# Tree embedding, linear-attention layers, iterated gated feed-forward, decoder, mixture of experts

A Trainium2 kernel in raw Bass, and a series of changes to it. Each change is traced through the code, then its result is given.

The kernel builds embeddings with one-hot matmuls, runs four attention layers, iterates a gated feed-forward block, and ends with a decoder and eight experts. The feed-forward loop makes 30 trips over four 256-column groups, so it has 120 slots plus three ending slots. In it `pe` multiplies and transposes, `act` applies Tanh, Silu and Square, `dve` adds, reduces and scales, and `pool` raises the sums to the power in `minus_half`. PSUM banks 0 to 3 hold the products of `f_gate`, and banks 4 to 7 hold the transposed state of each group. Each engine runs its own queue, and counting semaphores such as `f_gate_ready`, `f_squared`, `f_scaled` and `f_turned` order the engines against each other.

## The inputs

The reference program's inputs, by name, type and shape:

~~~text
x: int32 [1, 2048]
L0_tok_leaf_ids: int32 [2048, 8]
L0_tok_op_ids: int32 [2048, 7]
L0_tok_comp_emb: float32 [256, 64]
L0_tok_op_emb: float32 [64, 64]
L0_tok_W_bin: float32 [192, 64]
L0_tok_b_bin: float32 [64]
L0_tok_gamma: float32 [64]
L0_tok_beta: float32 [64]
L0_attn_Wq: float32 [4, 64, 64]
L0_attn_Wk: float32 [4, 64, 64]
L0_attn_Wv: float32 [4, 64, 64]
L0_attn_Wo: float32 [4, 64, 64]
L0_attn_bo: float32 [4, 64]
L0_attn_g1: float32 [4, 64]
L0_attn_b1: float32 [4, 64]
L0_attn_W1: float32 [4, 64, 256]
L0_attn_bf1: float32 [4, 256]
L0_attn_W2: float32 [4, 256, 64]
L0_attn_bf2: float32 [4, 64]
L0_attn_g2: float32 [4, 64]
L0_attn_b2: float32 [4, 64]
L0_ffn_ln_w: float32 [64]
L0_ffn_ln_b: float32 [64]
L0_ffn_W: float32 [64, 64]
L0_ffn_b: float32 [64]
L1_attn_w_qkv: float32 [64, 192]
L1_attn_w_proj: float32 [64, 64]
L1_attn_b_proj: float32 [64]
L1_attn_slopes: float32 [8]
L1_ffn_gamma: float32 [64]
L1_ffn_beta: float32 [64]
L1_ffn_Wr: float32 [64, 8]
L1_ffn_br: float32 [8]
L1_ffn_W1: float32 [8, 64, 128]
L1_ffn_b1: float32 [8, 128]
L1_ffn_W2: float32 [8, 128, 64]
L1_ffn_b2: float32 [8, 64]
~~~

## The kernel

This version passes the check below. Parts that the changes do not touch are left out, as marked.

~~~python
from contextlib import ExitStack
import concourse.bass as bass
from concourse import mybir
import numpy as np
P = 128
D = 64
S = 2048
HALVES = 2
COLS = S // HALVES
CH = 512
NCH = COLS // CH
NB = COLS // P
NG = 4
GC = COLS // NG
NT = S // P
HEADS = 8
DH = D // HEADS
LAYERS = 4
FF = 256
ITERS = 30
E = 8
HID = 128
LEAVES = 8
SLOTS = 16
EPS = 1e-5
NORM_GAIN = 100.0
HOT_BUFS = 4
# ... lines 28 to 31 left out
ALU = mybir.AluOpType
ACT = mybir.ActivationFunctionType
AX = mybir.AxisListType
WEIGHTS = [
# ... lines 36 to 43 left out
CONSTS = [
# ... lines 45 to 48 left out
LAYER_A = [("wqv", 2 * P), ("wk", P), ("wo", D), ("g1", 1), ("b1", 1), ("bo", 1)]
LAYER_B = [("w1", HALVES * FF), ("w2", 2 * D), ("bf1", 2), ("bf2", 1), ("g2", 1), ("b2", 1)]
def offsets(table):
    out, at = {}, 0
    for name, width in table:
        out[name] = (at, width)
        at += width
    return out, at
W_AT, W_N = offsets(WEIGHTS)
C_AT, C_N = offsets(CONSTS)
A_AT, A_N = offsets(LAYER_A)
B_AT, B_N = offsets(LAYER_B)
LATE = W_AT["dec_q"][0]
def build(nc, token_idx, id_table, weights, consts, layer_a, layer_b, out):
    ctx = ExitStack()
    with ctx:
        def sb(name, shape, dt=F32):
            return ctx.enter_context(nc.sbuf_tensor(name, shape, dt))
        def sem(name):
            return ctx.enter_context(nc.semaphore(name))
# ... lines 69 to 72 left out
        def W(name):
            at, n = W_AT[name]
            return wt[:, at:at + n]
        def C(name):
            at, n = C_AT[name]
            return ct[:, at:at + n]
        def A(name):
            at, n = A_AT[name]
            return la[:, at:at + n]
        def B(name):
            at, n = B_AT[name]
            return lb[:, at:at + n]
        def big(name):
            return sb(name, [P, COLS])
        def chunk(t, c):
            return t[:, c * CH:(c + 1) * CH]
        def group(t, g):
            return t[:, g * GC:(g + 1) * GC]
        ps = ctx.enter_context(nc.psum_tensor("ps", [P, 8, CH], F32))
# ... lines 92 to 118 left out
        def view(k, inner=None):
            t = space[:, k, :]
            return t if inner is None else t.rearrange("p (n w) -> p n w", w=inner)
# ... lines 122 to 142 left out
        q_T = view(6)
        k_part = sb("k_part", [P, 2])
        k_own = sb("k_own", [P, 1])
        k_neg = sb("k_neg", [P, 1])
        k_sums = sb("k_sums", [P, 2])
        k_half = sb("k_half", [P, 1])
        k_inv = sb("k_inv", [P, 1])
        ctx_T = sb("ctx_T", [P, D])
        mix = sb("mix", [P, P])
        act_h = sb("act_h", [P, 4, CH])
        f_state = view(0)
        f_tanh = view(1)
        f_mid = view(2)
        f_gate = view(4)
        f_wt = sb("f_wt", [P, P])
        f_w = sb("f_w", [P, P])
        f_sumsq = sb("f_sumsq", [P, NG, 4])
        f_rstd_sb = sb("f_rstd_sb", [P, NG, 4])
        minus_half = sb("minus_half", [P, 4])
        f_squares = sb("f_squares", [P, NT, D + 1])
        f_tok = view(5)
        f_c = sb("f_c", [P, 1])
        f_c_gain = sb("f_c_gain", [P, 1])
        dq = view(0)
        dk = view(1)
        dqd = view(2)
        q_heads = sb("q_heads", [P, 2, HALVES, HEADS, 2 * P])
        kd_tok = view(3, D)
        dv_tok = view(4, D)
        pick_b = sb("pick_b", [P, E * P], BF16)
        slope_neg = sb("slope_neg", [P, 1])
# ... lines 174 to 252 left out
        k_total = sem("k_total")
        ctx_ready = sem("ctx_ready")
        ctx_masked = sem("ctx_masked")
        mix_ps = sem("mix_ps")
        mix_ready = sem("mix_ready")
        attn_ready = sem("attn_ready")
        up_ready = sem("up_ready")
        gelu_ready = sem("gelu_ready")
        down_ready = sem("down_ready")
        f_state_ready = sem("f_state_ready")
        f_tanh_ready = sem("f_tanh_ready")
        f_mid_ready = sem("f_mid_ready")
        f_gate_ready = sem("f_gate_ready")
        f_squared = sem("f_squared")
        f_rstd = sem("f_rstd")
        f_centred = sem("f_centred")
        f_mapped = sem("f_mapped")
        f_summed = sem("f_summed")
        f_scaled = sem("f_scaled")
        f_turned = sem("f_turned")
        pool_order = sem("pool_order")
        d_qk_ps = sem("d_qk_ps")
        d_kv_ps = sem("d_kv_ps")
        d_q_ready = sem("d_q_ready")
        d_k_ready = sem("d_k_ready")
        d_kv_ready = sem("d_kv_ready")
        d_heads_ready = sem("d_heads_ready")
        d_upd_ps = sem("d_upd_ps")
        d_state_ready = sem("d_state_ready")
        d_scores = sem("d_scores")
        d_scored = sem("d_scored")
        d_block_out = sem("d_block_out")
# ... lines 285 to 302 left out
            def __init__(self, eng, s):
                self.eng, self.s, self.n, self.loop = eng, s, 0, None
            def did(self, ins):
                ins.then_inc(self.s, 1)
                self.n += 1
            def wait(self):
                n = self.n
                if self.loop is not None:
                    i, base, per = self.loop
                    n = i * per + n
                self.eng.wait_ge(self.s, n)
            def enter(self, i, per):
                self.loop = (i, self.n, per)
            def leave(self, count):
                _, base, per = self.loop
                assert self.n - base == per, self.n - base
                self.n = base + per * count
                self.loop = None
        UNITS = [(1, k, c) for k in range(4) for c in range(NCH)] \
            + [(2, k, c) for k in range(2) for c in range(NCH)] + [(3, 0, c) for c in range(NCH)]
        OP_SLOT = {1: LEAVES, 2: LEAVES + 4, 3: LEAVES + 6}
        KEEP_SLOT = SLOTS - 1
        LEAF_STEPS = [(n, half) for n, u in enumerate(UNITS) if u[0] == 1 for half in range(HALVES)]
        UPPER = [(n, half) for n, u in enumerate(UNITS) if u[0] > 1 for half in range(HALVES)]
        STEPS = len(LEAF_STEPS) + len(UPPER) // 3
        UPPER_FROM = len(LEAF_STEPS) // HALVES
        def sources(step):
            if step < len(LEAF_STEPS):
                n, half = LEAF_STEPS[step]
                _, k, c = UNITS[n]
                return [(slot, half, c) for slot in (2 * k, 2 * k + 1, OP_SLOT[1] + k)]
            q = 3 * (step - len(LEAF_STEPS))
            return [(OP_SLOT[UNITS[n][0]] + UNITS[n][1], half, UNITS[n][2]) for n, half in UPPER[q:q + 3]]
        def steps_for(n):
            return HALVES * (n + 1) if n < UPPER_FROM else len(LEAF_STEPS) + (HALVES * (n - UPPER_FROM) + 1) // 3 + 1
        def hot_row(n, half, row):
            if n < UPPER_FROM:
                return onehot[:, (HALVES * n + half) % HOT_BUFS, row, :]
            return upper_hot[:, HALVES * (n - UPPER_FROM) + half, :]
        def bank(n):
            return ps[:, n, :]
        SUM_BANKS = 3
        def sum_bank(n):
            return bank((3, 4, 7)[n % SUM_BANKS])
        def centred(g):
            return ps[:, g, 0:GC]
        def mapped(g):
            return ps[:, (g + NG - 1) % NG, GC:2 * GC]
        def runs(s, back, ending, t):
            return back > t if ending else not (isinstance(s, int) and s < back)
        block = ctx.enter_context(nc.Block())
        @block.sync
        def _(sp):
            sp.dma_start(idx[:, :], token_idx).then_inc(idx_in, 16)
            sp.dma_start(wt[:, 0:LATE], weights[:, 0:LATE]).then_inc(weights_in, 16)
            sp.dma_start(la[:, :], layer_a[0]).then_inc(layer_a_in, 16)
            sp.dma_start(lb[:, :], layer_b[0]).then_inc(layer_b_in, 16)
            sp.dma_start(wt[:, LATE:W_N], weights[:, LATE:W_N]).then_inc(late_weights_in, 16)
            for i in range(1, LAYERS):
                sp.wait_ge(attn_ready, i * NCH)
                sp.wait_ge(ln_in, i * 2 * NCH + NCH)
                sp.dma_start(la[:, :], layer_a[i]).then_inc(layer_a_in, 16)
                sp.wait_ge(down_ready, i * 8)
# ... lines 366 to 373 left out
        def _(pool):
# ... lines 375 to 388 left out
            with pool.Fori(0, ITERS) as i:
                for g in range(NG):
                    pool.wait_ge(f_summed, i * NG + (g + 1))
                    nc.gpsimd.tensor_tensor(f_rstd_sb[:, g, :], f_sumsq[:, g, :], minus_half[:, :], ALU.pow).then_inc(f_rstd, 1)
        @block.tensor
        def _(pe):
            def mm(o, l, r, start=True, stop=True, **kw):
                return nc.tensor.matmul(o, l, r, start=start, stop=stop, **kw)
            pe.wait_ge(weights_in, 16)
            pe.wait_ge(consts_in, 16)
            for k, name in enumerate(("wo_T", "wl_T", "wr_T")):
                mm(bank(0)[:, k * P:(k + 1) * P], W(name), C("center"))
            mm(bank(1)[:, 0:1], C("center"), W("tok_b")).then_inc(pe_prep, 1)
            pe.wait_ge(vec_prep, 1)
            for k in range(2):
# ... lines 404 to 418 left out
            def spread(g):
                if g >= 1:
                    pe.wait_ge(ids_wide_sb, g)
                for b, (slot, half, c) in enumerate(sources(g)):
                    last = mm(bank(b), ident_b[:, half * SLOTS + slot:half * SLOTS + slot + 1].broadcast_to([P, P]), chunk(ids_T, c))
                last.then_inc(ids_wide_ps, 1)
            def passes(n):
                level = UNITS[n][0]
                out = []
                if level == 1:
                    out = [(part[:, v, side * D:(side + 1) * D], 2 * side + v)
                           for part in (leaf_hi, leaf_mid, leaf_lo) for side in range(2) for v in range(2)]
                return out + [(op_hm[:, :], 4), (op_lo[:, :], 4)]
            def gather(n, some, ending):
                for q, (part, row) in enumerate(some):
                    for half in range(HALVES):
                        last = mm(sum_bank(n)[half * D:(half + 1) * D, :], part, hot_row(n, half, row),
                                  UNITS[n][0] == 1 and not ending and q == 0, ending and q == len(some) - 1,
                                  skip_group_check=True)
                        if ending and q == len(some) - 1:
                            last.then_inc(rows_summed, 1)
            def variance(n):
                pe.wait_ge(tree_sq, n + 1)
                mm(bank(5 + n % 2), C("mean"), squares[:, (n % 2) * CH:(n % 2 + 1) * CH]).then_inc(tree_var, 1)
# ... lines 443 to 469 left out
            def centre(n, c):
                pe.wait_ge(ln_in, n * NCH + (c + 1))
                mm(bank(c), C("center"), chunk(x, c)).then_inc(ln_centered, 1)
            def mean_square(n, c):
                pe.wait_ge(ln_squared, n * NCH + (c + 1))
                mm(bank(2 + c), C("mean"), chunk(squares, c)).then_inc(ln_var, 1)
            def ln(n):
                for c in range(NCH):
                    centre(n, c)
                for c in range(NCH):
                    mean_square(n, c)
            ln(0)
            ln(1)
            with pe.Fori(0, LAYERS) as i:
# ... lines 484 to 500 left out
                def turn_queries(c):
                    pe.wait_ge(q_normed, i * NCH + (c + 1))
                    for j in range(4 * c, 4 * c + 4):
                        last = nc.tensor.transpose(ps[:, 4 + c, (j % 4) * P:(j % 4 + 1) * P],
                                                   q_n[:, 2 * j:2 * j + 2, :].rearrange("p h d -> p (h d)"), C("ident"))
                    last.then_inc(q_turned, 1)
# ... lines 507 to 521 left out
                mm(ps[0:D, 2, 0:D], ctx_T[:, :], A("wo"))
                mm(ps[D:P, 2, 0:D], ctx_T[:, :], A("wo")).then_inc(mix_ps, 1)
                turn_queries(1)
                pe.wait_ge(mix_ready, i + 1)
# ... lines 526 to 531 left out
                def up(u):
                    c, half, m = ups[u]
                    if u % 4 == 0:
                        pe.wait_ge(hn_ready, i * 2 * NCH + (NCH + c + 1))
                    if u >= 4:
                        pe.wait_ge(gelu_ready, i * len(ups) + (u - 3))
                    mm(bank(4 + u % 4), B("w1")[:, (half * 2 + m) * P:(half * 2 + m + 1) * P], chunk(hn, c)).then_inc(up_ready, 1)
                def down_pair(u):
                    pe.wait_ge(gelu_ready, i * len(ups) + (u + 2))
                    for v in (u, u + 1):
                        c, half, m = ups[v]
                        last = mm(ps[half * D:(half + 1) * D, c, :], B("w2")[:, m * D:(m + 1) * D], act_h[:, v % 4, :],
                                  m == 0, m == 1)
                        last.then_inc(down_ready, 1)
                for u in (0, 2, 4, 6):
                    up(u)
                    up(u + 1)
                    if u == 4:
                        down_pair(0)
                        down_pair(2)
                centre(i * 2 + 3, 0)
                down_pair(4)
                down_pair(6)
                mean_square(i * 2 + 3, 0)
                centre(i * 2 + 3, 1)
                mean_square(i * 2 + 3, 1)
            N9 = 1 + 2 * LAYERS
            for g in range(NG):
                pe.wait_ge(f_state_ready, g // 2 + 1)
                mm(bank(4 + g)[:, 0:GC], C("ident"), group(f_state, g)).then_inc(f_turned, 1)
            def slot(s, t, ending=False):
                if runs(s, 1, ending, t):
                    g = (t - 1) % NG
                    pe.wait_ge(f_gate_ready, s)
                    for k in range(2):
                        j = 2 * g + k
                        last = mm(centred(g)[:, k * P:(k + 1) * P], f_gate[:, j * P:(j + 1) * P], C("center"))
                    last.then_inc(f_centred, 1)
                    if runs(s, 2, ending, t):
                        pe.wait_ge(f_squared, s - 1)
                    for k in range(2):
                        j = 2 * g + k
                        last = mm(mapped(g)[:, k * P:(k + 1) * P], f_gate[:, j * P:(j + 1) * P], f_w[:, :])
                    last.then_inc(f_mapped, 1)
                if runs(s, 3, ending, t):
                    g = (t - 3) % NG
                    pe.wait_ge(f_scaled, s - 2)
                    for k in range(2):
                        j = 2 * g + k
                        last = nc.tensor.transpose(bank(4 + g)[:, k * P:(k + 1) * P], f_tok[:, j * P:(j + 1) * P], C("ident"))
                    last.then_inc(f_turned, 1)
            for t in range(NG):
                slot(t, t)
            with pe.Fori(1, ITERS) as i:
                for t in range(NG):
                    slot(i * NG + t, t)
            for t in range(3):
                slot(ITERS * NG + t, t, True)
            ln(N9 + 1)
            pe.wait_ge(late_weights_in, 16)
            for c in range(NCH):
                pe.wait_ge(hn_ready, 2 * LAYERS * NCH + (c + 1))
                mm(bank(c), W("dec_q"), chunk(hn, c)).then_inc(d_qk_ps, 1)
                for j in range(4 * c, 4 * c + 4):
                    last = mm(ps[:, 4 + j // 2, (j % 2) * 2 * P:(j % 2 + 1) * 2 * P], hn[:, j * P:(j + 1) * P], W("dec_kv"))
                    if j % 2 == 1:
                        last.then_inc(d_kv_ps, 1)
# ... lines 599 to 601 left out
            for n in range(NT):
                mm(ps[0:D, 4 + n // 8, (n % 8) * D:(n % 8 + 1) * D], kd_tok[:, n, :], dv_tok[:, n, :])
                last = mm(ps[D:P, 4 + n // 8, (n % 8) * D:(n % 8 + 1) * D], kd_tok[:, n, :], dv_tok[:, n, :])
            last.then_inc(d_upd_ps, 1)
            score_units = [(j, g, half) for j in range(NB) for g in range(2) for half in range(HALVES)]
            def score(u):
                j, g, half = score_units[u]
                quarter = j // 2
                if u % 8 < 4:
                    pe.wait_ge(d_heads_ready, quarter * HALVES * HEADS + (u % 8 + 1) * 4)
                if u >= 4:
                    pe.wait_ge(d_scored, u - 3)
                rhs = q_heads[:, quarter % 2, half, 4 * g:4 * g + 4, (j % 2) * P:(j % 2 + 1) * P]
                mm(bank(u % 4), dk[:, j * P:(j + 1) * P], rhs).then_inc(d_scores, 1)
# ... lines 616 to 650 left out
            def up(u):
                e, c, half = units[u]
                if u >= 4:
                    pe.wait_ge(m_gelu, u - 3)
                mm(bank(u % 4), W("moe_w1")[:, (half * E + e) * P:(half * E + e + 1) * P], chunk(xn, c)).then_inc(m_up, 1)
# ... lines 656 to 685 left out
        def _(act):
            order = Order(act, act_order)
            A_ = nc.scalar.activation
# ... lines 689 to 694 left out
            order.wait()
            A_(tab_rstd[:, :], tab_rstd[:, :], ACT.Exp, scale=-0.5).then_inc(act_prep, 1)
            act.wait_ge(pe_prep, 4)
            act.wait_ge(vec_prep, 3)
            A_(ids_T[0:HALVES * SLOTS, :], ps[:, 3, :].bitcast(BF16)[0:HALVES * SLOTS, :], ACT.Copy).then_inc(act_prep, 1)
            def widen(g):
                act.wait_ge(ids_wide_ps, g + 1)
                if g >= 2:
                    act.wait_ge(onehot_ready, g - 1)
                A_(ids_wide[:, g % 2, :, :], ps[:, 0:3, :], ACT.Copy).then_inc(ids_wide_sb, 1)
            def root_mean(n):
                act.wait_ge(rows_summed, HALVES * (n + 1))
                if n >= 2:
                    act.wait_ge(tree_var, n - 1)
                sq = squares[:, (n % 2) * CH:(n % 2 + 1) * CH]
                A_(sq, sum_bank(n), ACT.Square, bias=tree_bias[:, 0:1]).then_inc(tree_sq, 1)
            def root_rest(n):
                lg = logs[:, (n % 2) * CH:(n % 2 + 1) * CH]
                act.wait_ge(tree_var, n + 1)
                order.did(A_(lg, bank(5 + n % 2), ACT.Ln, bias=eps_col[:, 0:1]))
                if n >= 2:
                    act.wait_ge(tree_node, n - 1)
                order.wait()
                A_(rstd[:, (n % 2) * CH:(n % 2 + 1) * CH], lg, ACT.Exp, scale=-0.5).then_inc(tree_rstd, 1)
            decays = [(decay[:, h, :], C("diff"), heads_neg[:, h:h + 1]) for h in range(HEADS)] \
                + [(q_decay[:, :], C("pos_row"), slope_neg[:, 0:1]), (k_decay[:, :], row_neg[:, :], C("pos_left")),
# ... lines 721 to 723 left out
            for n in range(len(UNITS)):
# ... lines 725 to 733 left out
                for dst, src, scale in decays[2 * (n - 5):2 * (n - 4)] if n >= 5 else []:
                    A_(dst, src, ACT.Exp, scale=scale).then_inc(act_prep, 1)
            root_rest(len(UNITS) - 1)
            def ln_square(n, c):
                act.wait_ge(ln_centered, n * NCH + (c + 1))
                A_(chunk(squares, c), bank(c), ACT.Square).then_inc(ln_squared, 1)
            def ln_root(n, c):
                act.wait_ge(ln_var, n * NCH + (c + 1))
                order.did(A_(chunk(logs, c), bank(2 + c), ACT.Ln, bias=eps_col[:, 0:1]))
                order.wait()
                A_(chunk(rstd, c), chunk(logs, c), ACT.Exp, scale=-0.5).then_inc(ln_rstd, 1)
            def ln(n):
                for c in range(NCH):
                    ln_square(n, c)
                for c in range(NCH):
                    ln_root(n, c)
            ln(0)
            ln(1)
            with act.Fori(0, LAYERS) as i:
# ... lines 753 to 757 left out
                for c in range(NCH):
                    for b in range(2 * c, 2 * c + 2):
                        act.wait_ge(q_shifted, i * 4 + (b + 1))
                        A_(v_tok[:, 4 * b:4 * b + 4, :], bank(4 + b).rearrange("p (n w) -> p n w", n=4)[:, :, D:2 * D],
                           ACT.Copy).then_inc(v_tok_ready, 1)
                    A_(q_e[:, 8 * c:8 * c + 8, :], q_sh[:, 8 * c:8 * c + 8, :], ACT.Exp).then_inc(q_exped, 1)
                for c in range(NCH):
                    act.wait_ge(k_turned, i * NCH + (c + 1))
                    A_(k_tok[:, 4 * c:4 * c + 4, :], bank(2 + c).rearrange("p (j w) -> p j w", j=4),
                       ACT.Copy).then_inc(k_tok_ready, 1)
                for c in range(NCH):
                    act.wait_ge(q_turned, i * NCH + (c + 1))
                    A_(chunk(q_T, c), bank(4 + c), ACT.Copy).then_inc(q_T_ready, 1)
                ln(i * 2 + 2)
                act.wait_ge(layer_b_in, i * 16 + 16)
                for u in range(8):
                    act.wait_ge(up_ready, i * 8 + (u + 1))
                    if u == 4:
                        act.wait_ge(down_ready, i * 8 + 4)
                    m = u // 2 % 2
                    A_(act_h[:, u % 4, :], bank(4 + u % 4), ACT.Gelu, bias=B("bf1")[:, m:m + 1]).then_inc(gelu_ready, 1)
                nc.scalar.preload_act_table_set(log_exp)
                for c in range(NCH):
                    ln_square(i * 2 + 3, c)
                    ln_root(i * 2 + 3, c)
            order.leave(LAYERS)
            nc.scalar.preload_act_table(ACT.Silu)
            def slot(s, t, ending=False):
                if runs(s, 1, ending, t):
                    g = (t - 1) % NG
                    act.wait_ge(f_mid_ready, s)
                    A_(group(f_gate, g), group(f_mid, g), ACT.Silu, scale=1.0 / NORM_GAIN).then_inc(f_gate_ready, 1)
                if not ending:
                    act.wait_ge(f_turned, s + 1)
                    A_(group(f_tanh, t), bank(4 + t)[:, 0:GC], ACT.Tanh, bias=f_c[:, 0:1], scale=1.0 / NORM_GAIN).then_inc(f_tanh_ready, 1)
                if runs(s, 1, ending, t):
                    g = (t - 1) % NG
                    act.wait_ge(f_centred, s)
                    A_(f_squares[:, 4 * g:4 * g + 4, 0:D].rearrange("p (j h) d -> p j h d", h=HALVES),
                       centred(g).rearrange("p (j h d) -> p j h d", j=2, h=HALVES),
                       ACT.Square).then_inc(f_squared, 1)
            for t in range(NG):
                slot(t, t)
            with act.Fori(1, ITERS) as i:
                for t in range(NG):
                    slot(i * NG + t, t)
            for t in range(3):
                slot(ITERS * NG + t, t, True)
            nc.scalar.preload_act_table_set(log_exp)
            ln(2 + 2 * LAYERS)
            for c in range(NCH):
                act.wait_ge(d_qk_ps, c + 1)
                A_(chunk(dq, c), bank(c), ACT.Copy, scale=DH ** -0.5).then_inc(d_q_ready, 1)
            for c in range(NCH):
                act.wait_ge(d_qk_ps, NCH + c + 1)
                A_(chunk(dk, c), bank(2 + c), ACT.Copy).then_inc(d_k_ready, 1)
            act.wait_ge(d_q_ready, NCH)
            for quarter in range(NB // 2):
                if quarter >= 2:
                    act.wait_ge(d_scores, (quarter - 1) * 8)
                for g, half in ((0, 0), (0, 1), (1, 0), (1, 1)):
                    for h in range(4 * g, 4 * g + 4):
                        m = half * HEADS + h
                        A_(q_heads[:, quarter % 2, half, h, :], dq[:, quarter * 2 * P:(quarter + 1) * 2 * P], ACT.Copy,
                           scale=C("head_mask")[:, m:m + 1]).then_inc(d_heads_ready, 1)
            for c in range(NCH):
                act.wait_ge(d_stated, (c + 1) * NB)
                A_(chunk(d_out, c), bank(6 + c), ACT.Copy).then_inc(d_out_sb, 1)
            ln(3 + 2 * LAYERS)
            ln(4 + 2 * LAYERS)
            act.wait_ge(gap_ready, 1)
            A_(gap_e[:, :], gap[:, :], ACT.Exp).then_inc(gap_exped, 1)
            for u in range(E * NCH * HALVES):
                e, v = u // (NCH * HALVES), u // HALVES
                act.wait_ge(m_up, u + 1)
                if u >= 4 and u % 2 == 0:
                    act.wait_ge(m_down, v - 1)
                A_(act_h[:, u % 4, :], bank(u % 4), ACT.Gelu, bias=W("moe_b1")[:, e:e + 1]).then_inc(m_gelu, 1)
                if u % 2 == 1:
                    act.wait_ge(share_w_ps, v + 1)
                    if v >= 2:
                        act.wait_ge(m_added, v - 1)
                    A_(share_w[:, v % 2, :], bank(6 + v % 2), ACT.Copy).then_inc(share_w_ready, 1)
            for c in range(NCH):
                act.wait_ge(final_turned, c + 1)
                A_(out_tok[:, 4 * c:4 * c + 4, :], bank(c).rearrange("p (j w) -> p j w", j=4), ACT.Copy).then_inc(final_tok, 1)
        @block.vector
        def _(dve):
            order = Order(dve, vec_order)
            V = nc.vector
            def TT(o, a, b, op):
                return V.tensor_tensor(o, a, b, op)
            def TS(o, a, s1, s2, op0, op1):
                return V.tensor_scalar(o, a, s1, s2, op0, op1)
            def STT(o, a, s, b, op0, op1):
                return V.scalar_tensor_tensor(out=o, in0=a, scalar=s, in1=b, op0=op0, op1=op1)
            order.did(V.memset(eps_col[:, :], EPS))
# ... lines 855 to 869 left out
            order.did(last)
            TT(comp_n[:, 1, :], comp_n[:, 1, :], W("tok_beta_row"), ALU.add).then_inc(vec_prep, 1)
            order.wait()
            dve.wait_ge(consts_in, 16)
# ... lines 874 to 881 left out
            order.did(V.tensor_copy(keep_b[:, 0:D], ident_b[:, KEEP_SLOT:KEEP_SLOT + 1].broadcast_to([P, D])))
            V.tensor_copy(keep_b[:, D:P], ident_b[:, SLOTS + KEEP_SLOT:SLOTS + KEEP_SLOT + 1].broadcast_to([P, D])).then_inc(vec_prep, 1)
            dve.wait_ge(pe_prep, 3)
            leaf = bank(4)[:, 0:2 * P].rearrange("p (k n) -> p k n", k=2)
# ... lines 886 to 902 left out
            order.wait()
            TS(f_wt[:, :], W("ffn_wT"), W("ffn_ln_w"), None, ALU.mult, ALU.bypass).then_inc(vec_prep, 1)
            dve.wait_ge(ids_in, 16 * NT)
            order.did(V.tensor_copy(ids_b[:, :, :], ids[:, :, :]))
            order.wait()
            TS(ids_b[:, :, KEEP_SLOT], idx[:, :], 1.0, None, ALU.is_gt, ALU.bypass).then_inc(vec_prep, 1)
            def compare(g):
                dve.wait_ge(ids_wide_sb, g + 1)
# ... lines 911 to 913 left out
                if g < len(LEAF_STEPS):
                    hot = onehot[:, g % HOT_BUFS, :, :]
                    for side in range(2):
                        for v in range(2):
                            TS(hot[:, 2 * side + v, :], wide_ids[:, side, :], C("vocab")[:, v:v + 1], None,
                               ALU.is_equal, ALU.bypass)
                    TS(hot[:, 4, :], wide_ids[:, 2, :], C("vocab")[:, 2:3], None, ALU.is_equal, ALU.bypass).then_inc(onehot_ready, 1)
                else:
                    q = 3 * (g - len(LEAF_STEPS))
                    TS(upper_hot[:, q:q + 3, :], wide_ids, C("vocab")[:, 2:3], None, ALU.is_equal, ALU.bypass).then_inc(onehot_ready, 1)
            def normal(n):
                level, k, c = UNITS[n]
                dve.wait_ge(tree_rstd, n + 1)
                o = chunk(norm_tmp, n % 2)
                r = chunk(rstd, n % 2)
                order.did(STT(o, sum_bank(n), tree_bias[:, 0:1], r, ALU.add, ALU.mult))
                order.wait()
                dst = node1[k] if level == 1 else node2[k] if level == 2 else hres
                TS(chunk(dst, c), o, W("tok_gamma"), W("tok_beta"), ALU.mult, ALU.add).then_inc(tree_node, 1)
            for g in range(HALVES):
                compare(g)
            for n in range(len(UNITS)):
# ... lines 936 to 941 left out
                if n == 4:
                    dve.wait_ge(late_weights_in, 16)
                    TS(slope_neg[:, :], W("slope_col"), -1.0, None, ALU.mult, ALU.bypass).then_inc(slopes_ready, 1)
                    TS(row_neg[:, :], W("slope_row"), -1.0, None, ALU.mult, ALU.bypass).then_inc(slopes_ready, 1)
                    TS(heads_neg[:, :], W("slope_heads"), -1.0, None, ALU.mult, ALU.bypass).then_inc(slopes_ready, 1)
                    V.tensor_copy(pick_b[:, :], C("pick_expert")).then_inc(slopes_ready, 1)
            normal(len(UNITS) - 1)
            dve.wait_ge(tree_node, len(UNITS))
            for c in range(NCH):
                dve.wait_ge(pe_prep, 5 + c)
                order.did(TT(chunk(hres, c), chunk(hres, c), bank(c), ALU.mult))
            order.wait()
            for c in range(NCH):
                V.tensor_copy(chunk(x, c), chunk(hres, c)).then_inc(ln_in, 1)
            dve.wait_ge(pe_prep, 7)
            dve.wait_ge(late_weights_in, 16)
            order.did(TS(f_w[:, :], bank(7)[:, 0:P], NORM_GAIN * D ** 0.5, None, ALU.mult, ALU.bypass))
            order.did(TT(f_c[:, :], bank(7)[:, P:P + 1], W("ffn_b"), ALU.add))
            order.wait()
            TS(f_c_gain[:, :], f_c[:, :], NORM_GAIN, None, ALU.mult, ALU.bypass).then_inc(vec_prep, 1)
            def ln(n, c, dst, inc, gamma=None, beta=None, plus=None, post=None):
                dve.wait_ge(ln_rstd, n * NCH + (c + 1))
                if gamma is None and plus is None:
                    TT(chunk(dst, c), bank(c), chunk(rstd, c), ALU.mult).then_inc(inc, 1)
                    return
                order.did(TT(chunk(norm_tmp, c), bank(c), chunk(rstd, c), ALU.mult))
                order.wait()
                if plus is not None:
                    TT(chunk(dst, c), chunk(norm_tmp, c), chunk(plus, c), ALU.add).then_inc(inc, 1)
                else:
                    TS(chunk(dst, c), chunk(norm_tmp, c), gamma, beta, ALU.mult, ALU.add).then_inc(inc, 1)
            for c in range(NCH):
                ln(0, c, x, ln_in, plus=C("pe"))
            def residual(c, src):
                order.did(TT(chunk(hres, c), chunk(hres, c), src, ALU.add))
                order.wait()
                V.tensor_copy(chunk(x, c), chunk(hres, c)).then_inc(ln_in, 1)
            def layer(i, last=False):
# ... lines 980 to 987 left out
                for b in range(4):
# ... lines 989 to 991 left out
                    if b == 0:
                        dve.wait_ge(k_swapped, i + 1)
                        dve.wait_ge(k_max, i + 1)
                        TS(k_neg[:, :], bank(2)[:, 0:1], k_own[:, 0:1], -1.0, ALU.max, ALU.mult).then_inc(k_negmax, 1)
                    order.wait()
                    ins = TT(q_sh[:, 4 * b:4 * b + 4, :].rearrange("p n (h d) -> p n h d", h=HEADS), q,
                             q_max[:, 4 * b:4 * b + 4, :].unsqueeze(3).broadcast_to([P, 4, HEADS, DH]), ALU.subtract)
                    ins.then_inc(q_shifted, 1)
                for c in range(NCH):
# ... lines 1001 to 1006 left out
                    TT(q_n[:, t, :].rearrange("p n (h d) -> p n h d", h=HEADS),
                       q_e[:, t, :].rearrange("p n (h d) -> p n h d", h=HEADS),
                       q_inv[:, t, :].unsqueeze(3).broadcast_to([P, 8, HEADS, DH]), ALU.mult).then_inc(q_normed, 1)
                dve.wait_ge(k_exped, i * NCH + NCH)
                TT(k_half[:, :], k_sums[:, 0:1], k_sums[:, 1:2], ALU.add).then_inc(k_summed, 1)
                dve.wait_ge(ctx_ready, i * 2 + 2)
                dve.wait_ge(pool_zeroed, 2)
                TT(ctx_T[:, :], ps[:, 0, 0:D], C("head_block"), ALU.mult).then_inc(ctx_masked, 1)
                dve.wait_ge(k_total, i + 1)
                order.did(V.reciprocal(k_inv[:, :], bank(1)[:, 0:1]))
# ... lines 1017 to 1019 left out
                order.wait()
                TS(mix[D:P, D:P], ps[D:P, 2, 0:D], k_inv[D:P, 0:1], DH ** -0.5, ALU.mult, ALU.mult).then_inc(mix_ready, 1)
                for c in range(NCH):
                    dve.wait_ge(attn_ready, i * NCH + (c + 1))
                    STT(chunk(x, c), bank(6 + c), A("bo"), chunk(x, c), ALU.add, ALU.add).then_inc(ln_in, 1)
                dve.wait_ge(layer_b_in, i * 16 + 16)
                for c in range(NCH):
                    ln(i * 2 + 2, c, hn, hn_ready, gamma=B("g2"), beta=B("b2"))
                for c in range(NCH):
                    dve.wait_ge(down_ready, i * 8 + (4 * c + 4))
                    dve.wait_ge(ln_in, (i * 2 + 3) * NCH)
                    layer_out = STT(chunk(x, c), bank(c), B("bf2"), chunk(x, c), ALU.add, ALU.add)
                    if last:
                        order.did(layer_out)
                        order.wait()
                        residual(c, chunk(x, c))
                    else:
                        layer_out.then_inc(ln_in, 1)
            with dve.Fori(0, LAYERS - 1) as i:
                order.enter(i, 16)
                layer(i)
            order.leave(LAYERS - 1)
            layer(LAYERS - 1, True)
            N9 = 1 + 2 * LAYERS
            dve.wait_ge(pool_order, 2)
            for c in range(NCH):
                dve.wait_ge(ln_rstd, N9 * NCH + (c + 1))
                order.did(TT(chunk(norm_tmp, c), bank(c), chunk(rstd, c), ALU.mult))
                order.wait()
                TS(chunk(f_state, c), chunk(norm_tmp, c), NORM_GAIN, f_c_gain[:, 0:1], ALU.mult, ALU.subtract).then_inc(f_state_ready, 1)
            def slot(s, t, ending=False):
                if runs(s, 2, ending, t):
                    g = (t - 2) % NG
                    dve.wait_ge(f_rstd, s - 1)
                    dve.wait_ge(f_mapped, s - 1)
                    TT(group(f_tok, g).rearrange("p (j h d) -> p j h d", j=2, h=HALVES),
                       mapped(g).rearrange("p (j h d) -> p j h d", j=2, h=HALVES),
                       f_rstd_sb[:, g, :].rearrange("p (j h) -> p j h", j=2).unsqueeze(3).broadcast_to([P, 2, HALVES, D]), ALU.mult).then_inc(f_scaled, 1)
                if not ending:
                    dve.wait_ge(f_tanh_ready, s + 1)
                    STT(group(f_mid, t), bank(4 + t)[:, 0:GC], f_c_gain[:, 0:1], group(f_tanh, t), ALU.add, ALU.add).then_inc(f_mid_ready, 1)
                if runs(s, 1, ending, t):
                    g = (t - 1) % NG
                    dve.wait_ge(f_squared, s)
                    V.tensor_reduce(f_sumsq[:, g, :], f_squares[:, 4 * g:4 * g + 4, :], AX.X, ALU.add).then_inc(f_summed, 1)
            for t in range(NG):
                slot(t, t)
            with dve.Fori(1, ITERS) as i:
                for t in range(NG):
                    slot(i * NG + t, t)
            for t in range(3):
                slot(ITERS * NG + t, t, True)
            for c in range(NCH):
                dve.wait_ge(f_turned, ITERS * NG + 2 * c + 2)
                for g in (2 * c, 2 * c + 1):
                    order.did(TS(group(norm_tmp, g), bank(4 + g)[:, 0:GC], 1.0 / NORM_GAIN, f_c[:, 0:1], ALU.mult, ALU.add))
                order.wait()
                residual(c, chunk(norm_tmp, c))
# ... lines 1078 to 1165 left out
            dve.wait_ge(share_T_ready, 1)
            V.tensor_copy(share_T[0:3 * 2 * E, :], ps[:, 5, :].bitcast(BF16)[0:3 * 2 * E, :]).then_inc(share_T_ready, 1)
            for v in range(E * NCH):
                e, c = v // 2, v % 2
# ... lines 1170 to 1173 left out
                if v >= 2:
                    dve.wait_ge(m_added, v - 1)
                TT(chunk(hres, c), chunk(hres, c), y_part[:, v % 2, :], ALU.add).then_inc(m_added, 1)
def pack(table, columns, n):
    at, width = offsets(table)
    out = np.zeros(n + (P, width), np.float32)
    for name, (a, w) in at.items():
        v = np.asarray(columns[name])
        out[..., a:a + w] = v
    return out
def twice(v):
    return np.concatenate([v, v]).reshape(P, 1)
def diagonal(*blocks):
    a, b = blocks
    out = np.zeros(a.shape[:-2] + (P, a.shape[-1] + b.shape[-1]), np.float32)
    out[..., :D, :a.shape[-1]] = a
    out[..., D:, a.shape[-1]:] = b
    return out
# ... lines 1192 to 1219 left out
def kernel(**inputs):
# ... lines 1221 to 1258 left out
    def column(v):
        return np.concatenate([v, v], 1)[:, :, None]
# ... lines 1261 to 1279 left out
    args = [nc.dram_tensor(name, v.shape, mybir.dt.from_np(v.dtype), kind="ExternalInput").ap() for name, v in arrays.items()]
    out = nc.dram_tensor("out", (1, S, D), F32, kind="ExternalOutput").ap()
# ... lines 1282 to 1285 left out
~~~

## The check

Each version is built for the chip and then run in the instruction-level simulator with its race detector on. The run must end, and the outputs must be finite and agree with the reference within bounds. A version can fail by a data race (a PSUM bank conflict among them), a semaphore race, a deadlock, NaN or inf, wrong values, a read of memory that it has not written, or a refusal by the build. The simulator fills memory that was never written with NaN and refuses most reads of bytes that still belong to an earlier tile.

## Change 1, to the kernel above

~~~diff
--- before.py
+++ after.py
@@ -155,7 +155,7 @@
         f_mid = view(2)
         f_gate = view(4)
         f_wt = sb("f_wt", [P, P])
-        f_w = sb("f_w", [P, P])
+        f_w = sb("f_w", [P, 2 * P])
         f_sumsq = sb("f_sumsq", [P, NG, 4])
         f_rstd_sb = sb("f_rstd_sb", [P, NG, 4])
         minus_half = sb("minus_half", [P, 4])
@@ -265,8 +265,7 @@
         f_gate_ready = sem("f_gate_ready")
         f_squared = sem("f_squared")
         f_rstd = sem("f_rstd")
-        f_centred = sem("f_centred")
-        f_mapped = sem("f_mapped")
+        f_products = sem("f_products")
         f_summed = sem("f_summed")
         f_scaled = sem("f_scaled")
         f_turned = sem("f_turned")
@@ -560,19 +559,6 @@
                 pe.wait_ge(f_state_ready, g // 2 + 1)
                 mm(bank(4 + g)[:, 0:GC], C("ident"), group(f_state, g)).then_inc(f_turned, 1)
             def slot(s, t, ending=False):
-                if runs(s, 1, ending, t):
-                    g = (t - 1) % NG
-                    pe.wait_ge(f_gate_ready, s)
-                    for k in range(2):
-                        j = 2 * g + k
-                        last = mm(centred(g)[:, k * P:(k + 1) * P], f_gate[:, j * P:(j + 1) * P], C("center"))
-                    last.then_inc(f_centred, 1)
-                    if runs(s, 2, ending, t):
-                        pe.wait_ge(f_squared, s - 1)
-                    for k in range(2):
-                        j = 2 * g + k
-                        last = mm(mapped(g)[:, k * P:(k + 1) * P], f_gate[:, j * P:(j + 1) * P], f_w[:, :])
-                    last.then_inc(f_mapped, 1)
                 if runs(s, 3, ending, t):
                     g = (t - 3) % NG
                     pe.wait_ge(f_scaled, s - 2)
@@ -580,6 +566,12 @@
                         j = 2 * g + k
                         last = nc.tensor.transpose(bank(4 + g)[:, k * P:(k + 1) * P], f_tok[:, j * P:(j + 1) * P], C("ident"))
                     last.then_inc(f_turned, 1)
+                if not ending:
+                    pe.wait_ge(f_gate_ready, s + 1)
+                    for k in range(2):
+                        j = 2 * t + k
+                        last = mm(bank(t)[:, k * 2 * P:(k + 1) * 2 * P], f_gate[:, j * P:(j + 1) * P], f_w[:, :])
+                    last.then_inc(f_products, 1)
             for t in range(NG):
                 slot(t, t)
             with pe.Fori(1, ITERS) as i:
@@ -783,18 +775,16 @@
             order.leave(LAYERS)
             nc.scalar.preload_act_table(ACT.Silu)
             def slot(s, t, ending=False):
-                if runs(s, 1, ending, t):
-                    g = (t - 1) % NG
-                    act.wait_ge(f_mid_ready, s)
-                    A_(group(f_gate, g), group(f_mid, g), ACT.Silu, scale=1.0 / NORM_GAIN).then_inc(f_gate_ready, 1)
                 if not ending:
                     act.wait_ge(f_turned, s + 1)
                     A_(group(f_tanh, t), bank(4 + t)[:, 0:GC], ACT.Tanh, bias=f_c[:, 0:1], scale=1.0 / NORM_GAIN).then_inc(f_tanh_ready, 1)
+                    act.wait_ge(f_mid_ready, s + 1)
+                    A_(group(f_gate, t), group(f_mid, t), ACT.Silu, scale=1.0 / NORM_GAIN).then_inc(f_gate_ready, 1)
                 if runs(s, 1, ending, t):
                     g = (t - 1) % NG
-                    act.wait_ge(f_centred, s)
+                    act.wait_ge(f_products, s)
                     A_(f_squares[:, 4 * g:4 * g + 4, 0:D].rearrange("p (j h) d -> p j h d", h=HALVES),
-                       centred(g).rearrange("p (j h d) -> p j h d", j=2, h=HALVES),
+                       bank(g).rearrange("p (j w) -> p j w", w=2 * P)[:, :, P:2 * P].rearrange("p j (h d) -> p j h d", h=HALVES),
                        ACT.Square).then_inc(f_squared, 1)
             for t in range(NG):
                 slot(t, t)
@@ -955,7 +945,8 @@
                 V.tensor_copy(chunk(x, c), chunk(hres, c)).then_inc(ln_in, 1)
             dve.wait_ge(pe_prep, 7)
             dve.wait_ge(late_weights_in, 16)
-            order.did(TS(f_w[:, :], bank(7)[:, 0:P], NORM_GAIN * D ** 0.5, None, ALU.mult, ALU.bypass))
+            order.did(V.tensor_copy(f_w[:, P:2 * P], C("center")))
+            order.did(TS(f_w[:, 0:P], bank(7)[:, 0:P], NORM_GAIN * D ** 0.5, None, ALU.mult, ALU.bypass))
             order.did(TT(f_c[:, :], bank(7)[:, P:P + 1], W("ffn_b"), ALU.add))
             order.wait()
             TS(f_c_gain[:, :], f_c[:, :], NORM_GAIN, None, ALU.mult, ALU.bypass).then_inc(vec_prep, 1)
@@ -1048,16 +1039,15 @@
                 order.wait()
                 TS(chunk(f_state, c), chunk(norm_tmp, c), NORM_GAIN, f_c_gain[:, 0:1], ALU.mult, ALU.subtract).then_inc(f_state_ready, 1)
             def slot(s, t, ending=False):
-                if runs(s, 2, ending, t):
-                    g = (t - 2) % NG
-                    dve.wait_ge(f_rstd, s - 1)
-                    dve.wait_ge(f_mapped, s - 1)
-                    TT(group(f_tok, g).rearrange("p (j h d) -> p j h d", j=2, h=HALVES),
-                       mapped(g).rearrange("p (j h d) -> p j h d", j=2, h=HALVES),
-                       f_rstd_sb[:, g, :].rearrange("p (j h) -> p j h", j=2).unsqueeze(3).broadcast_to([P, 2, HALVES, D]), ALU.mult).then_inc(f_scaled, 1)
                 if not ending:
                     dve.wait_ge(f_tanh_ready, s + 1)
                     STT(group(f_mid, t), bank(4 + t)[:, 0:GC], f_c_gain[:, 0:1], group(f_tanh, t), ALU.add, ALU.add).then_inc(f_mid_ready, 1)
+                if runs(s, 3, ending, t):
+                    g = (t - 3) % NG
+                    dve.wait_ge(f_rstd, s - 2)
+                    TT(group(f_tok, g).rearrange("p (j h d) -> p j h d", j=2, h=HALVES),
+                       bank(g).rearrange("p (j w) -> p j w", w=2 * P)[:, :, 0:P].rearrange("p j (h d) -> p j h d", h=HALVES),
+                       f_rstd_sb[:, g, :].rearrange("p (j h) -> p j h", j=2).unsqueeze(3).broadcast_to([P, 2, HALVES, D]), ALU.mult).then_inc(f_scaled, 1)
                 if runs(s, 1, ending, t):
                     g = (t - 1) % NG
                     dve.wait_ge(f_squared, s)
~~~

The change merges the `center` and `f_w` matmuls of the feed-forward loop into one pass over a doubled `f_w` that fills `bank(t)`, replaces `f_centred` and `f_mapped` with `f_products`, and shifts the stages between slots. Two things are to be checked: whether both readers of `bank(t)` finish before `pe` rewrites it, and whether the waits on `f_scaled`, `f_turned` and `f_gate_ready` form no cycle.

In slot `s`, `pe` fills `bank(t)` with two 256-column matmuls, 512 fp32 in all, and rewrites it in slot `s + 4`. Square reads columns `P:2 * P` of each half in `act` slot `s + 1`; the multiply reads columns `0:P` in `dve` slot `s + 3`. For `bank(0)`, the second matmul raises `f_products` to 1, Square raises `f_squared` to 1, the reduction `f_summed`, and `pool` raises `f_rstd`. The multiply in slot 3 waits for that 1 and raises `f_scaled` to 1. `pe` slot 3 waits for that value before its transposes, so the rewrite in slot 4 follows both readers.

Tanh in slot `s` needs `f_turned` at `s + 1`. Four initial matmuls plus one increment per slot from slot 3 supply it by `pe` slot `s - 1`. Tanh releases `f_mid`, which releases Silu (`f_gate_ready` at `s + 1`) and precedes the multiply (`f_scaled` at `s - 2`). Those are the two `pe` waits of slot `s`. The multiply's `f_rstd` comes from the reduction of slot `s - 2`, and Square's `f_products` from `pe` slot `s - 1`. Every edge points backwards, so no circle closes.

Verdict: it passes the check.

Result: the version passed the check.

## Change 2, to the kernel above

~~~diff
--- before.py
+++ after.py
@@ -345,9 +345,9 @@
         def sum_bank(n):
             return bank((3, 4, 7)[n % SUM_BANKS])
         def centred(g):
-            return ps[:, g, 0:GC]
+            return ps[:, g % 2, g // 2 * GC:(g // 2 + 1) * GC]
         def mapped(g):
-            return ps[:, (g + NG - 1) % NG, GC:2 * GC]
+            return ps[:, 2 + g % 2, g // 2 * GC:(g // 2 + 1) * GC]
         def runs(s, back, ending, t):
             return back > t if ending else not (isinstance(s, int) and s < back)
         block = ctx.enter_context(nc.Block())
@@ -560,19 +560,6 @@
                 pe.wait_ge(f_state_ready, g // 2 + 1)
                 mm(bank(4 + g)[:, 0:GC], C("ident"), group(f_state, g)).then_inc(f_turned, 1)
             def slot(s, t, ending=False):
-                if runs(s, 1, ending, t):
-                    g = (t - 1) % NG
-                    pe.wait_ge(f_gate_ready, s)
-                    for k in range(2):
-                        j = 2 * g + k
-                        last = mm(centred(g)[:, k * P:(k + 1) * P], f_gate[:, j * P:(j + 1) * P], C("center"))
-                    last.then_inc(f_centred, 1)
-                    if runs(s, 2, ending, t):
-                        pe.wait_ge(f_squared, s - 1)
-                    for k in range(2):
-                        j = 2 * g + k
-                        last = mm(mapped(g)[:, k * P:(k + 1) * P], f_gate[:, j * P:(j + 1) * P], f_w[:, :])
-                    last.then_inc(f_mapped, 1)
                 if runs(s, 3, ending, t):
                     g = (t - 3) % NG
                     pe.wait_ge(f_scaled, s - 2)
@@ -580,6 +567,16 @@
                         j = 2 * g + k
                         last = nc.tensor.transpose(bank(4 + g)[:, k * P:(k + 1) * P], f_tok[:, j * P:(j + 1) * P], C("ident"))
                     last.then_inc(f_turned, 1)
+                if not ending:
+                    pe.wait_ge(f_gate_ready, s + 1)
+                    for k in range(2):
+                        j = 2 * t + k
+                        last = mm(centred(t)[:, k * P:(k + 1) * P], f_gate[:, j * P:(j + 1) * P], C("center"))
+                    last.then_inc(f_centred, 1)
+                    for k in range(2):
+                        j = 2 * t + k
+                        last = mm(mapped(t)[:, k * P:(k + 1) * P], f_gate[:, j * P:(j + 1) * P], f_w[:, :])
+                    last.then_inc(f_mapped, 1)
             for t in range(NG):
                 slot(t, t)
             with pe.Fori(1, ITERS) as i:
@@ -783,13 +780,11 @@
             order.leave(LAYERS)
             nc.scalar.preload_act_table(ACT.Silu)
             def slot(s, t, ending=False):
-                if runs(s, 1, ending, t):
-                    g = (t - 1) % NG
-                    act.wait_ge(f_mid_ready, s)
-                    A_(group(f_gate, g), group(f_mid, g), ACT.Silu, scale=1.0 / NORM_GAIN).then_inc(f_gate_ready, 1)
                 if not ending:
                     act.wait_ge(f_turned, s + 1)
                     A_(group(f_tanh, t), bank(4 + t)[:, 0:GC], ACT.Tanh, bias=f_c[:, 0:1], scale=1.0 / NORM_GAIN).then_inc(f_tanh_ready, 1)
+                    act.wait_ge(f_mid_ready, s + 1)
+                    A_(group(f_gate, t), group(f_mid, t), ACT.Silu, scale=1.0 / NORM_GAIN).then_inc(f_gate_ready, 1)
                 if runs(s, 1, ending, t):
                     g = (t - 1) % NG
                     act.wait_ge(f_centred, s)
~~~

The change pairs groups in shared banks through `centred` and `mapped`, moves Silu and both matmuls into the group's own slot, and drops the `pe` wait on `f_squared`. Two things are to be checked: whether `f_gate_ready` orders each `centred(t)` write after the Square reading that bank, and whether each `mapped(t)` write comes after the `dve` read of the other group in its bank.

`pe` writes `centred(t)` in slot `s` after `pe.wait_ge(f_gate_ready, s + 1)`. The group sharing that bank is the one of slot `s - 2`, whose Square runs in `act` slot `s - 1` and raises `f_squared` to `s - 1`. The Silu that posts `s + 1` waits for `f_mid_ready` at `s + 1`. `dve` posts that in slot `s`, behind its slot `s - 1` reduction, which itself waited for `f_squared` at `s - 1`. For slot 2, group 0's Square has therefore finished before `centred(2)` enters bank 0.

Groups 0 and 2 share bank 2 for `mapped`, and groups 1 and 3 share bank 3. The multiply in `dve` slot `s` reads group `s - 2` and stands ahead of the `f_mid` step. The Trainium skill's page "PSUM — Partial Sum Buffer" gives VectorE a strict FIFO queue and makes an attached increment a completion signal. In slot 2 the order is the read of `mapped(0)`, `f_mid_ready` 3, Silu, `f_gate_ready` 3, then the write of `mapped(2)`. The multiply's own `dve.wait_ge(f_mapped, s - 1)` puts it behind its group's matmuls.

Verdict: it passes the check.

Result: the version passed the check.

## Change 3, on top of change 2

~~~diff
--- before.py
+++ after.py
@@ -1043,16 +1043,16 @@
                 order.wait()
                 TS(chunk(f_state, c), chunk(norm_tmp, c), NORM_GAIN, f_c_gain[:, 0:1], ALU.mult, ALU.subtract).then_inc(f_state_ready, 1)
             def slot(s, t, ending=False):
-                if runs(s, 2, ending, t):
-                    g = (t - 2) % NG
-                    dve.wait_ge(f_rstd, s - 1)
-                    dve.wait_ge(f_mapped, s - 1)
+                if not ending:
+                    dve.wait_ge(f_tanh_ready, s + 1)
+                    STT(group(f_mid, t), bank(4 + t)[:, 0:GC], f_c_gain[:, 0:1], group(f_tanh, t), ALU.add, ALU.add).then_inc(f_mid_ready, 1)
+                if runs(s, 3, ending, t):
+                    g = (t - 3) % NG
+                    dve.wait_ge(f_rstd, s - 2)
+                    dve.wait_ge(f_mapped, s - 2)
                     TT(group(f_tok, g).rearrange("p (j h d) -> p j h d", j=2, h=HALVES),
                        mapped(g).rearrange("p (j h d) -> p j h d", j=2, h=HALVES),
                        f_rstd_sb[:, g, :].rearrange("p (j h) -> p j h", j=2).unsqueeze(3).broadcast_to([P, 2, HALVES, D]), ALU.mult).then_inc(f_scaled, 1)
-                if not ending:
-                    dve.wait_ge(f_tanh_ready, s + 1)
-                    STT(group(f_mid, t), bank(4 + t)[:, 0:GC], f_c_gain[:, 0:1], group(f_tanh, t), ALU.add, ALU.add).then_inc(f_mid_ready, 1)
                 if runs(s, 1, ending, t):
                     g = (t - 1) % NG
                     dve.wait_ge(f_squared, s)
~~~

The change moves the `f_tok` multiply on `dve` behind the `f_mid` step and has it handle the group of three slots back instead of two. Two things are to be checked: whether the `pe` transposes waiting on `f_scaled` can proceed without a cycle through `f_turned` and `f_tanh_ready`, and whether a wait separates the read of `mapped(g)` from `pe` writes to the same bank.

`pe` slot `s` waits for `f_scaled` at `s - 2`, which the multiply of `dve` slot `s` posts. That multiply stands behind the `f_mid` step, which needs `f_tanh_ready` at `s + 1`, and Tanh needs `f_turned` at `s + 1`. Four initial matmuls plus one increment per slot from slot 3 supply that by `pe` slot `s - 1`. The multiply's `f_rstd` and `f_mapped` counts come from earlier slots, so there is no cycle.

`mapped(0)` is columns 0 to 255 of bank 2, and `mapped(2)` is columns 256 to 511 of the same bank. `dve` reads `mapped(0)` in slot 3 after `dve.wait_ge(f_mapped, s - 2)`, a count of 1. `pe` writes `mapped(2)` in slot 2 once `f_gate_ready` is 3, which rests on the `f_mid` step of `dve` slot 2, ahead of that read. The latest `pe` work that `dve` otherwise knows of is `centred(1)`, behind `f_squared` at 2; the `f_turned` count behind `f_tanh_ready` at 4 comes from the initial matmuls.

Nothing separates the write of `mapped(2)` from the read. The Trainium skill's page "PSUM — Partial Sum Buffer" counts disjoint columns of one bank as a collision.

Verdict: it fails with a data race.

Result: the version failed with a data race.

~~~text
PsumBankConflict: PSUM bank conflict (core 0): DVE READ(ps) and the earlier PE WRITE(ps) both use PSUM bank 2, partitions 0-31, and nothing orders them: the earlier instruction is PE instruction #671 and engine DVE is only synchronized with PE instructions through #665. Two engines may not access one 2048-byte PSUM bank within the same 32-partition quadrant at the same time, reads included and whether or not their bytes overlap (here partitions 0-127 on PE and 0-127 on DVE): the bank is one single-ported RAM per partition and the hardware does not arbitrate. On trn2 the NEFF runs to completion and NRT reports TRAINIUM_NC_ERROR_TYPE_PSUM_COLLISION (NRT_EXEC_COMPLETED_WITH_ERR, code 1004), a colliding read can return corrupted data and a colliding Activation or DVE write is mostly dropped; measured for every pairing of a PE write, an Activation read or write and a DVE read or write in one block, clean across quadrants and across banks. Order the two with a semaphore wait, or put them on different banks. (neuron-cc's scheduler fences such pairs, in a pass concourse does not run; Tile serializes the accesses to each PSUM bank.)
[cut]
~~~

## Change 4, on top of change 1

~~~diff
--- before.py
+++ after.py
@@ -343,10 +343,6 @@
         SUM_BANKS = 3
         def sum_bank(n):
             return bank((3, 4, 7)[n % SUM_BANKS])
-        def centred(g):
-            return ps[:, g, 0:GC]
-        def mapped(g):
-            return ps[:, (g + NG - 1) % NG, GC:2 * GC]
         def runs(s, back, ending, t):
             return back > t if ending else not (isinstance(s, int) and s < back)
         block = ctx.enter_context(nc.Block())
@@ -775,6 +771,10 @@
             order.leave(LAYERS)
             nc.scalar.preload_act_table(ACT.Silu)
             def slot(s, t, ending=False):
+                if runs(s, 1, ending, t):
+                    g = (t - 1) % NG
+                    act.wait_ge(f_mid_ready, s)
+                    A_(group(f_gate, g), group(f_mid, g), ACT.Silu, scale=1.0 / NORM_GAIN).then_inc(f_gate_ready, 1)
                 if not ending:
                     act.wait_ge(f_turned, s + 1)
                     A_(group(f_tanh, t), bank(4 + t)[:, 0:GC], ACT.Tanh, bias=f_c[:, 0:1], scale=1.0 / NORM_GAIN).then_inc(f_tanh_ready, 1)
~~~

The change deletes the helpers `centred` and `mapped` and adds to the `act` `slot` a Silu step for the previous slot's group, ahead of the Tanh. Two things are to be checked: whether `f_gate_ready` reaches `s + 1` only once the Silu for `group(f_gate, t)` has finished, and whether every `act` write of `f_gate` is ordered against the `pe` matmuls reading it.

From slot 1 to slot 119, `act` issues two Silu steps per slot, each with `.then_inc(f_gate_ready, 1)`. Slot 0 posts 1 for group 0. In slot 1 the added step has `g = (t - 1) % NG` equal to 0 and posts 2 before the Silu of group 1 has run. `pe` slot 1 waits for 2, so it can read group 1 of `f_gate` before it is written.

The added step also rewrites `group(f_gate, 0)`, which the `pe` matmuls of slot 0 read once `f_gate_ready` is 1. Its only wait is `act.wait_ge(f_mid_ready, s)`, a count of 1 that was reached before slot 0's Silu started.

That count covers slot 0's Tanh and not slot 0's Silu, which wrote the same 256 columns. The Trainium skill's page "ScalarE: Activation LUTs" states that back-to-back ACTIVATEs overlap, so the two `act` writes of `group(f_gate, 0)` are unordered. This is met first: the count fault needs this very step's increment. Their values are equal, so any wrong result would come from the count fault.

Verdict: it fails with a data race.

Result: the version failed with a data race.

~~~text
RaceCondition: Single-core race (core 0)
WRITE(space) without proper synchronization with prior op WRITE(space) which is Activation instruction #219, but this WRITE is only synchronized with Activation instructions through #218.
Prior Instruction I-1738 : ACT Activation wait:S[f_mid_ready]>=1 out=[dt.float32@space_set+4096:[[8192, 128], [1, 256]]] in=[dt.float32@space_set+2048:[[8192, 128], [1, 256]], 0, 0.01, 0] func=ActivationFunctionType.Silu  update:S[f_gate_ready]++1
Current Instruction I-1740 : ACT Activation wait:S[f_mid_ready]>=1 out=[dt.float32@space_set+4096:[[8192, 128], [1, 256]]] in=[dt.float32@space_set+2048:[[8192, 128], [1, 256]], 0, 0.01, 0] func=ActivationFunctionType.Silu  update:S[f_gate_ready]++1
~~~
